# A change to a kernel

A Trainium2 kernel in raw Bass. Each change is traced through the code before it is run; then its result is given, and at the end why.

## The inputs

From the reference program:

~~~python
kernel_name = 'mk_adj_preln_d1_adj_512_c38185'
_drawn_inputs = setup_inputs
def setup_inputs(seed: int = 0):
    np.random.seed(seed)
    _w = jnp.asarray
    def _rec_inputs():
        import jax
        import jax.numpy as jnp
        _gk = jax.random.key(seed)
        x = -0.0005963 + 1.001 * jax.random.normal(jax.random.fold_in(_gk, 1), (6144, 512), jnp.float32)
        _w = (1.0 + jnp.arange(6144, dtype=jnp.float32)) ** -0.5
        _w = _w / _w.mean()
        _pij = jnp.clip(0.000651042 * _w[:, None] * _w[None, :], 0.0, 1.0)
        _a = jax.random.uniform(jax.random.fold_in(_gk, 2), (6144, 6144)) < _pij
        adj = _a.astype(jnp.int32)
        return x, adj
    x, adj = _rec_inputs()
    def _L0_gnn_setup():
        import jax, jax.numpy as jnp
        import numpy as np
        N = 6144
        IN_FEATS = 512
        OUT_FEATS = 64
        NHEADS = 8
        ALPHA = 0.2
        NEG_BIG = -9000000000000000.0
        key = jax.random.key(seed)
        k_x, k_adj, k_w, k_a1, k_a2 = jax.random.split(key, 5)
        x = jax.random.normal(k_x, (N, IN_FEATS), dtype=jnp.float32)
        adj = jax.random.randint(k_adj, (N, N), 0, 2, dtype=jnp.int32)
        gain = 1.414
        bw = gain * np.sqrt(6.0 / (IN_FEATS + OUT_FEATS))
        W = jax.random.uniform(k_w, (NHEADS, IN_FEATS, OUT_FEATS), jnp.float32, -bw, bw)
        ba = gain * np.sqrt(6.0 / (OUT_FEATS + 1))
        a1 = jax.random.uniform(k_a1, (NHEADS, OUT_FEATS), jnp.float32, -ba, ba)
        a2 = jax.random.uniform(k_a2, (NHEADS, OUT_FEATS), jnp.float32, -ba, ba)
        return {'x': x, 'adj': adj, 'W': W, 'a1': a1, 'a2': a2}
    _L0_gnn_all = _L0_gnn_setup()
    _L0_gnn_in = {k: v for k, v in _L0_gnn_all.items() if k in ('W', 'a1', 'a2', )}
    del _L0_gnn_all
    return {
        "x": x,
        "adj": adj,
        "L0_gnn_W": _L0_gnn_in["W"],
        "L0_gnn_a1": _L0_gnn_in["a1"],
        "L0_gnn_a2": _L0_gnn_in["a2"],
    }
def setup_inputs(seed=0):
    import zlib
    import numpy as np
    out = dict(_drawn_inputs(seed))
    spreads = {}
    factors = {}
    for name, (base, spread) in spreads.items():
        noise = np.random.default_rng([zlib.crc32(name.encode()), seed]).standard_normal(out[name].shape)
        drawn = base * np.exp(spread * noise) if base else spread * noise
        out[name] = jnp.asarray(drawn.astype(out[name].dtype))
    for name, factor in factors.items():
        out[name] = (out[name] * factor).astype(out[name].dtype)
    return out
~~~

## The kernel

This version passes the check below. Parts that the changes do not touch are left out, as marked.

~~~python
# ... lines 1 to 3 stand in the diff
F32 = mybir.dt.float32
BF16 = mybir.dt.bfloat16
I32 = mybir.dt.int32
ALU = mybir.AluOpType
ACT = mybir.ActivationFunctionType
AX = mybir.AxisListType
P = 128
N = 6144
D = 512
H = 8
F = 64
HF = H * F
TILES = N // P
KC = D // P
# ... lines 18 to 21 left out
FLAG_SPREAD = 60.0
STEP = 1 << 14
INFO = 2 + 2 * H
GROUP = 1024
# ... lines 26 to 32 stand in the diff
    marks = sorted(marks)
    kept = [0]
    for m in marks[1:]:
        if m - kept[-1] >= narrowest:
# ... lines 37 to 43 stand in the diff
        self.tile, self.lo, self.hi, self.slots = tile, lo, hi, slots
        self.direct, self.rest = blocks
        self.segments = [s for s in segments if lo <= s[0] < hi]
        self.kind, self.place, self.first, self.last = kind, place, first, last
# ... lines 48 to 52 left out
def make_visits():
    visits = []
    eighths = [128 * round(N * (k / 8) ** 2 / 128) for k in range(9)]
    fine = cuts(96, eighths)
# ... lines 57 to 63 stand in the diff
        visits.append(Visit(t, 0, N, middle, 24, edge_blocks(t), "B", t, True, True))
    wide = even_shares(4)
    for t in range(12, TILES):
        visits.append(Visit(t, 0, N, wide, 16, edge_blocks(t), "C", t - 12, True, True))
    return visits
VISITS = make_visits()
V = len(VISITS)
# ... lines 71 to 77 stand in the diff
class Unit:
    def __init__(self, parts, group):
        v = VISITS[parts[0]]
        self.parts, self.group, self.tile, self.kind, self.slots = parts, group, v.tile, v.kind, v.slots
        self.direct, self.rest, self.first, self.last = v.direct, v.rest, v.first, v.last
# ... lines 83 to 85 left out
def make_units():
    units, v, group = [], 0, 0
    while v < len(VISITS):
        a = VISITS[v]
        b = VISITS[v + 1] if v + 1 < len(VISITS) else a
# ... lines 91 to 100 left out
RESTS = max(u.rests for u in UNITS)
def broadcast_rows(ap, rows=P):
    return bass.AP(tensor=ap.tensor, offset=ap.offset, ap=[[0, rows]] + list(ap.ap))
def S1(sb):
    return sb["s12"][:, 0]
def S2(sb):
# ... lines 107 to 127 stand in the diff
        product = ctx.enter_context(nc.sbuf_tensor("product", [P, 2, 2, H, F], F32))
        w_loaded, a_loaded, ones_set = (ctx.enter_context(nc.semaphore(n)) for n in ("w_loaded", "a_loaded", "ones_set"))
        product_done, folded = (ctx.enter_context(nc.semaphore(n)) for n in ("product_done", "folded"))
        block = ctx.enter_context(nc.Block())
        @block.sync
        def _(sp):
            sp.dma_start(sb["x_rows"][:, 0], x[0:P]).then_inc(sb["x_loaded"][0], 16)
            sp.dma_start(a_rows[:, 0], broadcast_rows(a1)).then_inc(a_loaded, 16)
            sp.dma_start(a_rows[:, 1], broadcast_rows(a2)).then_inc(a_loaded, 16)
            for kc in range(KC):
                sp.dma_start(sb["W"][:, kc, :].rearrange("p (h f) -> p h f", h=H),
                             W[:, kc * P:(kc + 1) * P, :].rearrange("h p f -> p h f")).then_inc(w_loaded, 16)
# ... lines 140 to 146 stand in the diff
            pool.wait_ge(ones_set, 1)
            nc.gpsimd.affine_select(out=sb["ident"][:], in_=sb["ones"][:], compare_op=ALU.is_equal, fill=0.0,
# ... lines 149 to 157 stand in the diff
                dve.wait_ge(product_done, kc + 1)
                nc.vector.tensor_reduce(sb["Wa"][:, kc, :], product[:, kc % 2].rearrange("p a h f -> p (a h) f"),
                                        AX.X, ALU.add).then_inc(folded, 1)
            dve.wait_ge(a_loaded, 32)
            for kc in range(KC):
# ... lines 163 to 165 left out
                nc.vector.tensor_tensor(product[:, kc % 2], sb["W"][:, kc, :].rearrange("p (h f) -> p h f", h=H)
                                        .unsqueeze(1).to_broadcast([P, 2, H, F]), a_rows[:], ALU.mult).then_inc(product_done, 1)
# ... lines 168 to 170 left out
def project_and_scan(nc, sb, x, adj, table):
    of_tile = [[v for v in VISITS if v.tile == t] for t in range(TILES)]
    x_rows, adj_rows, x_loaded, adj_loaded = (sb[n] for n in ("x_rows", "adj_rows", "x_loaded", "adj_loaded"))
    HB = 3
    with ExitStack() as ctx:
        def buf(name, shape, dtype=F32):
            return ctx.enter_context(nc.sbuf_tensor(name, shape, dtype))
        def psum(name, shape):
            return ctx.enter_context(nc.psum_tensor(name, shape, F32))
        def sem(name):
            return ctx.enter_context(nc.semaphore(name))
        stats = buf("stats", [P, TILES, 6])
        both, gap = buf("both", [P, TILES, 3]), buf("gap", [P, TILES, 3])
        weight_of_gap, minus_half, eps = buf("weight_of_gap", [P, 1]), buf("minus_half", [P, 1]), buf("eps", [P, 1])
# ... lines 185 to 194 stand in the diff
        stats_done, moment_step, squares_done, std_done = sem("stats_done"), sem("moment_step"), sem("squares_done"), sem("std_done")
# ... lines 196 to 207 stand in the diff
        def _(sp):
            for t in range(TILES):
                if t >= 1:
                    sp.wait_ge(h_copied, t)
                    sp.dma_start(table[(t - 1) * P:t * P], h_rows[:, (t - 1) % HB]).then_inc(stored[(t - 1) % HB], 16)
                if t + XB < TILES:
# ... lines 214 to 222 stand in the diff
                sp.wait_ge(stored[u], 16 * (TILES // HB))
        @block.vector
        def _(dve):
            def moments(t):
                if t < TILES:
                    dve.wait_ge(x_loaded[t % XB], 16 * (t // XB + 1))
                    nc.vector.bn_stats(stats[:, t], x_rows[:, t % XB]).then_inc(stats_done, 1)
            def scale(t):
# ... lines 231 to 248 stand in the diff
                for v in shares:
                    steps = 2 * (v.slots // 8) - 1
# ... lines 251 to 258 stand in the diff
                        dve.wait_ge(cut_step, cut + n)
                    else:
                        dve.wait_ge(cands_ready, t)
                    if n % 2 == 0:
                        nc.vector.max(best, part).then_inc(cut_step, 1)
                    else:
                        nc.vector.match_replace(part, best, part, 0.0).then_inc(cut_step, 1)
                    return
            def steps_of(t):
# ... lines 268 to 284 stand in the diff
                cut = 0
                for which, v in enumerate(shares):
                    steps, u = 2 * (v.slots // 8) - 1, which % 2
                    width = 8 * len(v.segments)
                    dve.wait_ge(segments_done, ends[which])
                    begin, end = ends[which], ends[min(which + 1, len(shares) - 1)]
                    for n in range(steps):
                        r = n // 2
                        best = found[:, u, 8 * r:8 * r + 8]
                        if n:
                            dve.wait_ge(crowd_step, cut)
                        if n % 2 == 0:
                            nc.vector.max(best, cands[:, u, 0:width]).then_inc(crowd_step, 1)
                        else:
                            nc.vector.match_replace(cands[:, u, 0:width], best, cands[:, u, 0:width], -1.0).then_inc(crowd_step, 1)
# ... lines 300 to 303 left out
                    nc.vector.tensor_scalar(sb["info" + v.kind][:, v.place, 0:v.slots], found[:, u, 0:v.slots],
                                            -float(STEP), 0.0, ALU.add, ALU.max).then_inc(crowd_done, 1)
                    if which == 0:
                        moments(2)
                        scale(1)
            moments(0)
            moments(1)
# ... lines 311 to 341 stand in the diff
                    act.wait_ge(squares_done, t + 1)
                    nc.scalar.activation(std[:, t:t + 1], squares[:, t:t + 1], ACT.Sqrt, bias=eps[:], scale=1.0 / D).then_inc(std_done, 1)
            def norm(t):
                if t < TILES:
# ... lines 346 to 348 left out
                    nc.scalar.activation(normed[:, t % 2], x_rows[:, t % XB], ACT.Relu, bias=shift[:, t:t + 1],
                                         scale=rstd[:, t:t + 1]).then_inc(norm_done, 1)
# ... lines 351 to 364 left out
            deviation(0)
            norm(0)
            deviation(1)
# ... lines 368 to 378 stand in the diff
            def turn(t):
                if t < TILES:
                    pe.wait_ge(norm_done, t + 1)
# ... lines 382 to 400 left out
        def _(pool):
            nc.gpsimd.memset(weight_of_gap[:], D / 4.0).then_inc(consts_set, 1)
# ... lines 403 to 406 left out
            def spread(t):
# ... lines 408 to 410 left out
                nc.gpsimd.tensor_tensor(both[:, t], stats[:, t, 0:3], stats[:, t, 3:6], ALU.add).then_inc(moment_step, 1)
                nc.gpsimd.tensor_tensor(gap[:, t, 0:1], stats[:, t, 4:5], stats[:, t, 1:2], ALU.subtract).then_inc(moment_step, 1)
                pool.wait_ge(moment_step, 4 * t + 2)
                nc.gpsimd.tensor_tensor(gap[:, t, 1:2], gap[:, t, 0:1], gap[:, t, 0:1], ALU.mult).then_inc(moment_step, 1)
                pool.wait_ge(moment_step, 4 * t + 3)
                nc.gpsimd.tensor_tensor(gap[:, t, 2:3], gap[:, t, 1:2], weight_of_gap[:], ALU.mult).then_inc(moment_step, 1)
                pool.wait_ge(moment_step, 4 * t + 4)
                nc.gpsimd.tensor_tensor(squares[:, t:t + 1], both[:, t, 2:3], gap[:, t, 2:3], ALU.add).then_inc(squares_done, 1)
            def offset(t):
# ... lines 420 to 422 left out
                nc.gpsimd.tensor_tensor(scaled[:, t:t + 1], both[:, t, 1:2], rstd[:, t:t + 1], ALU.mult).then_inc(scaled_done, 1)
                pool.wait_ge(scaled_done, t + 1)
                nc.gpsimd.tensor_tensor(shift[:, t:t + 1], scaled[:, t:t + 1], minus_half[:], ALU.mult).then_inc(shift_done, 1)
            def add_up(t):
                pool.wait_ge(h_copied, t + 1)
# ... lines 428 to 459 stand in the diff
            for t in range(TILES):
                offset(t + 1)
                spread(t + 2)
# ... lines 463 to 469 stand in the diff
        def buf(name, shape, dtype=F32):
            return ctx.enter_context(nc.sbuf_tensor(name, shape, dtype))
        def sem(name):
            return ctx.enter_context(nc.semaphore(name))
        used = {kind: buf("used" + kind, [P, COUNT[kind], SLOTS[kind]]) for kind in "ABC"}
# ... lines 475 to 481 stand in the diff
        raw, bound = buf("raw", [P, TILES, H]), sb["bound"]
        flags, worst = buf("flags", [P, TILES + V + H]), buf("worst", [P, 1])
        mean_row, flag_f = buf("mean_row", [1, 2, TABLE]), buf("flag_f", [1, 1])
# ... lines 485 to 488 left out
        made, step, summed, stored = sem("made"), sem("step"), sem("summed"), sem("mean_stored")
        degrees_ready, extremes_ready = sem("degrees_ready"), sem("extremes_ready")
        worst_ready, mean_ready, filled = sem("worst_ready"), sem("mean_ready"), sem("filled")
# ... lines 492 to 501 left out
        def _(pool):
# ... lines 503 to 505 left out
            for v0, v1 in runs(lambda v: v.direct):
                ins = nc.gpsimd.memset(taken[:, v0:v1], float(VISITS[v0].direct))
            ins.then_inc(filled, 1)
            nc.gpsimd.affine_select(out=earlier[:], in_=sb["ones"][:], compare_op=ALU.is_gt, fill=0.0,
# ... lines 510 to 512 left out
        def _(dve):
            n = [0]
            def did(ins):
                n[0] += 1
                ins.then_inc(step, 1)
            def settle():
                dve.wait_ge(step, n[0])
            for kind in "ABC":
# ... lines 521 to 533 stand in the diff
            did(nc.vector.tensor_copy(in_slots[:, 2:TILES], degree[:, 10:V]))
            settle()
            did(nc.vector.tensor_scalar(listed[:], listed[:], 0.0, None, ALU.max))
            settle()
            dve.sem_inc(degrees_ready, 1)
            for v0, v1 in runs(lambda v: (v.kind, v.direct)):
                w = VISITS[v0]
                did(nc.vector.tensor_scalar(falling[:, v0:v1, 0:w.direct], sb["info" + w.kind][:, w.place:w.place + v1 - v0, 0:w.direct],
                                            -1.0, float(N + 1), ALU.mult, ALU.add))
            did(nc.vector.tensor_scalar(empty[:, 0:1], in_slots[:, 0:1], 0.0, None, ALU.is_equal))
            did(nc.vector.tensor_scalar(empty[:, 8:9], in_slots[:, 1:2], 0.0, None, ALU.is_equal))
            did(nc.vector.tensor_scalar(empty[:, 10:V], in_slots[:, 2:TILES], 0.0, None, ALU.is_equal))
# ... lines 546 to 574 left out
            for kind in "ABC":
                f, c, s = FIRST[kind], COUNT[kind], SLOTS[kind]
                info = sb["info" + kind]
                did(nc.vector.tensor_tensor(info[:, :, s:s + 1], psA[:, f:f + c].unsqueeze(2), taken[:, f:f + c].unsqueeze(2),
                                            ALU.subtract))
                did(nc.vector.tensor_copy(info[:, :, s + 1:s + 2], row_no[:].unsqueeze(2).to_broadcast([P, c, 1])))
                shares = {"A": [(0, 8, 0, 1)], "B": [(0, 2, 1, 1), (2, 12, 2, 10)], "C": [(0, 36, 12, 36)]}[kind]
                for p0, p1, t0, nt in shares:
                    for src, o in ((S1(sb), 2), (bound, 2 + H)):
                        part = src[:, t0:t0 + nt]
# ... lines 585 to 593 stand in the diff
            settle()
            did(nc.vector.tensor_reduce(worst[:], flags[:], AX.X, ALU.max))
            settle()
            dve.sem_inc(worst_ready, 1)
            dve.wait_ge(summed, 4)
            did(nc.vector.tensor_scalar(mean_row[:, 0, 0:HF], psC[0:1, 0:HF], 1.0 / N, None, ALU.mult))
            did(nc.vector.tensor_copy(mean_row[:, 0, HF:TABLE], bound8[0:1, 0:H]))
            did(nc.vector.memset(mean_row[:, 1, HF:TABLE], NEG_BIG))
# ... lines 602 to 604 left out
            did(nc.vector.tensor_scalar(flag_f[:], psA[0:1, 0:1], 0.0, None, ALU.is_gt))
# ... lines 606 to 608 left out
        def _(pe):
# ... lines 610 to 614 left out
            nc.tensor.matmul(psB[:, 0:V], sb["ones"][:], listed[:], start=True, stop=True).then_inc(summed, 1)
            pe.wait_ge(extremes_ready, 1)
            nc.tensor.matmul(psD[:, 0:2 * H], sb["ones"][0:H, :], ext[:], start=True, stop=True).then_inc(summed, 1)
            nc.tensor.matmul(psC[:, 0:HF], sb["ones"][:], sb["node_sum"][:], start=True, stop=True).then_inc(summed, 1)
            pe.wait_ge(worst_ready, 1)
            nc.tensor.matmul(psA[0:1, 0:1], worst[:], sb["ones"][:, 0:1], start=True, stop=True).then_inc(summed, 1)
        @block.sync
        def _(sp):
            sp.wait_ge(mean_ready, 1)
            sp.dma_start(table[N:N + 2].rearrange("(o r) d -> o r d", o=1), mean_row[:]).then_inc(stored, 16)
            sp.wait_ge(stored, 16)
def attend_edges(nc, sb, x, table, out):
    AHEAD, TURNS = 3, 4
    with ExitStack() as ctx:
        def buf(name, shape, dtype=F32):
            return ctx.enter_context(nc.sbuf_tensor(name, shape, dtype))
        def psum(name, shape):
            return ctx.enter_context(nc.psum_tensor(name, shape, F32))
        def sem(name):
            return ctx.enter_context(nc.semaphore(name))
# ... lines 635 to 638 left out
        slot, key = buf("slot", [P, RESTS]), buf("key", [P, RESTS])
# ... lines 640 to 649 left out
        gathered = [sem(f"gathered{u}") for u in range(AHEAD)]
        x_loaded, stored = ([sem(f"{n}{u}") for u in range(2)] for n in ("xe_loaded", "out_stored"))
        made = sem("counted")
        squared, owners, looked_up, facts_done = sem("squared"), sem("owners"), sem("looked_up"), sem("facts_done")
        front_step, columns, added_s, leaky, shifted = sem("front_step"), sem("columns"), sem("added_s"), sem("leaky"), sem("shifted")
        turned, weights, weighted, summed = sem("turned"), sem("weights"), sem("weighted"), sem("rows_summed")
        weights_kept = sem("weights_kept")
        below_done, agg_done, grown_done, finished = sem("below_done"), sem("agg_done"), sem("grown_done"), sem("finished")
        recips, kept_done = sem("recips"), sem("kept_done")
# ... lines 659 to 677 left out
        def _(pool):
# ... lines 679 to 695 left out
        def _(sp):
# ... lines 697 to 711 left out
        def _(act):
# ... lines 713 to 729 left out
            def grow(g):
                w = GROUPED[g]
                act.wait_ge(agg_done, g + 1)
                nc.scalar.activation(below[:, 0:w.n], agg[:, g % 2, 0:w.n], ACT.Relu, scale=-1.0).then_inc(below_done, 1)
                act.wait_ge(below_done, g + 1)
                nc.scalar.activation(grown[:, g % 2, 0:w.n], below[:, 0:w.n], ACT.Exp, scale=-1.0).then_inc(grown_done, 1)
# ... lines 736 to 755 left out
        def _(dve):
# ... lines 757 to 768 left out
            def front(u):
# ... lines 770 to 776 left out
                nc.vector.tensor_tensor(slot[:, 0:q].rearrange("p (a r) -> p a r", a=w.n),
                                        list_no[:, 0:w.rest].unsqueeze(1).to_broadcast([P, w.n, w.rest]),
                                        rows[:, :, s].rearrange("p (a r) -> p a r", a=w.n), ALU.subtract).then_inc(front_step, 1)
                dve.wait_ge(front_step, 4 * u + 1)
                nc.vector.tensor_tensor(pick, edge_no[:, 0:s].unsqueeze(1).to_broadcast([P, q, s]),
                                        slot[:, 0:q].unsqueeze(2).to_broadcast([P, q, s]), ALU.is_equal).then_inc(front_step, 1)
                dve.wait_ge(front_step, 4 * u + 2)
                nc.vector.tensor_tensor(pick, pick, rows[:, :, 0:s], ALU.mult).then_inc(front_step, 1)
                dve.wait_ge(front_step, 4 * u + 3)
                nc.vector.tensor_reduce(key[:, 0:q], pick, AX.X, ALU.add).then_inc(front_step, 1)
# ... lines 787 to 789 left out
                nc.vector.tensor_scalar(column[:, u % AHEAD, 0:q], key[:, 0:q], -1.0, float(N + 1), ALU.mult, ALU.add).then_inc(columns, 1)
# ... lines 791 to 801 left out
            def score_edges(u):
# ... lines 803 to 806 left out
                nc.vector.tensor_tensor(by_part(score[:, 0, 0:d], w), by_part(nodes[:, k, 0:d, HF:TABLE], w), of_parts(S1(sb), w),
                                        ALU.add).then_inc(added_s, 1)
                nc.vector.tensor_tensor(score[:, 0, d:b], nodes[:, k, d:b, HF:TABLE], rows[:, :, s + 2:s + 2 + H],
                                        ALU.add).then_inc(added_s, 1)
                dve.wait_ge(added_s, 2 * u + 2)
                nc.vector.scalar_tensor_tensor(score[:, 1, 0:b], score[:, 0, 0:b], ALPHA, score[:, 0, 0:b],
                                               ALU.mult, ALU.max).then_inc(leaky, 1)
# ... lines 814 to 816 left out
                nc.vector.tensor_tensor(by_part(score[:, 2, 0:d], w), by_part(score[:, 1, 0:d], w), of_parts(sb["bound"], w),
                                        ALU.subtract).then_inc(shifted, 1)
                nc.vector.tensor_tensor(score[:, 2, d:b], score[:, 1, d:b], rows[:, :, s + 2 + H:s + INFO],
                                        ALU.subtract).then_inc(shifted, 1)
            def weigh(u):
# ... lines 822 to 825 left out
                for lo, hi in ((0, w.directs), (w.directs, w.blocks)):
                    nc.vector.tensor_tensor(by_head(weighted_h, u % 2, lo, hi), by_head(nodes, u % AHEAD, lo, hi),
                                            psW[:, lo:hi].unsqueeze(3).to_broadcast([P, hi - lo, H, F]),
                                            ALU.mult).then_inc(weighted, 1)
            def normalise(g):
# ... lines 831 to 837 left out
                nc.vector.tensor_tensor(by_head(agg, o, 0, w.n), by_head(psO, o, 0, w.n),
                                        recip[:, 0:w.n * H].rearrange("p (a h) -> p a h", h=H).unsqueeze(3).to_broadcast([P, w.n, H, F]),
                                        ALU.mult).then_inc(agg_done, 1)
                dve.wait_ge(agg_done, g + 1)
                dve.wait_ge(x_loaded[o], 16 * (g // 2 + 1))
                nc.vector.scalar_tensor_tensor(kept[:, o, 0:w.n], agg[:, o, 0:w.n], 0.0, x_part[:, o, 0:w.n],
                                               ALU.max, ALU.add).then_inc(kept_done, 1)
            def finish(g):
# ... lines 846 to 850 left out
                nc.vector.scalar_tensor_tensor(result[:, o, 0:w.n], grown[:, o, 0:w.n], -1.0, kept[:, o, 0:w.n],
                                               ALU.add, ALU.add).then_inc(finished, 1)
# ... lines 853 to 873 left out
        def _(pe):
# ... lines 875 to 912 left out
def lay_out_s2(nc, sb, s2_rows):
    BATCH = 4
    with ExitStack() as ctx:
# ... lines 916 to 924 left out
        def _(pe):
# ... lines 926 to 932 left out
        def _(dve):
# ... lines 934 to 937 left out
        def _(act):
# ... lines 939 to 942 left out
        def _(sp):
# ... lines 944 to 948 left out
        def _(pool):
# ... lines 950 to 953 left out
def dense_attention(nc, sb, x, adj, table, s2_rows, out):
# ... lines 955 to 957 left out
    with ExitStack() as ctx:
        s2b = ctx.enter_context(nc.sbuf_tensor([P, PAIR, N], F32))
        h_pair = ctx.enter_context(nc.sbuf_tensor([P, TILES, PAIR * F], F32))
        adj_rows = ctx.enter_context(nc.sbuf_tensor([P, N], I32))
# ... lines 962 to 965 left out
        rowsum = ctx.enter_context(nc.sbuf_tensor([P, PAIR], F32))
# ... lines 967 to 972 left out
        sem = lambda name: ctx.enter_context(nc.semaphore(name))
        pair_loaded, adj_loaded, x_loaded = sem("pair_loaded"), sem("adj_loaded"), sem("x_loaded")
        barred_done, scores_done = sem("barred_done"), sem("scores_done")
        max_part, max_done = sem("max_part"), sem("max_done")
        leaky_done, probs_done = sem("leaky_done"), sem("probs_done")
        transposed, probsT_done, summed_bank = sem("transposed"), sem("probsT_done"), sem("summed_bank")
        fin_part, fin_neg, fin_exp, fin_done = sem("fin_part"), sem("fin_neg"), sem("fin_exp"), sem("fin_done")
        stored = sem("stored")
# ... lines 981 to 983 left out
        def _(sp):
            sp.sem_inc(stored, 16)
            with sp.Fori(0, PAIRS) as g:
# ... lines 987 to 991 left out
                with sp.Fori(0, TILES) as t:
                    step = g * TILES + t
                    sp.wait_ge(barred_done, step + 1)
                    sp.dma_start(adj_rows[:], adjt[bass.ds(t, 1)][0]).then_inc(adj_loaded, 16)
# ... lines 996 to 1003 left out
        def _(dve):
            for ahead in (fin_done, barred_done, scores_done, fin_neg):
                dve.sem_inc(ahead, 1)
            with dve.Fori(0, PAIRS) as g:
                with dve.Fori(0, TILES) as t:
                    step = g * TILES + t
                    dve.wait_ge(pair_loaded, 48 * g + 48)
                    dve.wait_ge(adj_loaded, 16 * step + 16)
                    dve.wait_ge(scores_done, 2 * step + 1)
                    nc.vector.tensor_scalar(barred[:], adj_rows[:], 0.0, NEG_BIG, ALU.is_le, ALU.mult).then_inc(barred_done, 1)
                    dve.wait_ge(barred_done, step + 2)
                    dve.wait_ge(summed_bank, 2 * BANKS * step + 1)
                    for u in range(PAIR):
                        s1 = S1(sb)[:, bass.ds(t, 1), bass.ds(g * PAIR + u, 1)].rearrange("p a b -> p (a b)")
                        nc.vector.scalar_tensor_tensor(probs[:, u], barred[:], s1, s2b[:, u], ALU.add, ALU.add).then_inc(scores_done, 1)
                        dve.wait_ge(scores_done, 2 * step + u + 2)
                        nc.vector.scalar_tensor_tensor(probs[:, u], probs[:, u], ALPHA, probs[:, u],
                                                       ALU.mult, ALU.max).then_inc(leaky_done, 1)
                        dve.wait_ge(leaky_done, 2 * step + u + 1)
                        nc.vector.tensor_reduce(small[:, u, 0:1], probs[:, u], AX.X, ALU.max).then_inc(max_part, 1)
                        dve.wait_ge(max_part, 2 * step + u + 1)
                        nc.vector.tensor_scalar(rowmax[:, u:u + 1], small[:, u, 0:1], -1.0, None, ALU.mult).then_inc(max_done, 1)
# ... lines 1026 to 1037 left out
                    for u in range(PAIR):
                        nc.vector.tensor_scalar(fin[:, 0, u * F:(u + 1) * F], psO[:, u, 0:F], recip[:, u:u + 1], None,
                                                ALU.mult).then_inc(fin_part, 1)
# ... lines 1041 to 1043 left out
                    nc.vector.scalar_tensor_tensor(fin[:, 3], fin[:, 0], 0.0, x_part[:], ALU.max, ALU.add).then_inc(fin_neg, 1)
                    dve.wait_ge(fin_neg, 2 * step + 3)
                    dve.wait_ge(fin_exp, step + 1)
                    nc.vector.scalar_tensor_tensor(fin[:, 3], fin[:, 2], -1.0, fin[:, 3], ALU.add, ALU.add).then_inc(fin_done, 1)
        @block.scalar
        def _(act):
            with act.Fori(0, PAIRS) as g:
                with act.Fori(0, TILES) as t:
                    step = g * TILES + t
                    for u in range(PAIR):
                        act.wait_ge(max_done, 2 * step + u + 1)
                        nc.scalar.activation(probs[:, u], probs[:, u], ACT.Exp, bias=rowmax[:, u:u + 1],
                                             accum_out=rowsum[:, u:u + 1]).then_inc(probs_done, 1)
# ... lines 1057 to 1059 left out
        def _(pe):
# ... lines 1061 to 1090 left out
def build(nc, x, adj, W, a1, a2, out):
    table = nc.dram_tensor("table", (N + 2, TABLE), F32).ap()
    s2_rows = nc.dram_tensor("s2_rows", (H, N), F32).ap()
    with ExitStack() as ctx:
        def buf(name, shape, dtype=F32):
            return ctx.enter_context(nc.sbuf_tensor(name, shape, dtype))
        sb = {name: buf(name, shape) for name, shape in (("ident", [P, P]), ("ones", [P, P]),
                                                         ("s12", [P, 2, TILES, H]))}
        sb["flag"] = buf("flag", [1, 1], I32)
        with ExitStack() as edges:
            def tmp(name, shape, dtype=F32):
# ... lines 1102 to 1108 stand in the diff
            tmp("bound", [P, TILES, H])
# ... lines 1110 to 1120 stand in the diff
                project_and_scan(nc, sb, x, adj, table)
            plan(nc, sb, table)
            attend_edges(nc, sb, x, table, out)
        flag = nc.values_load(sb["flag"][0:1, 0:1], min_val=0, max_val=1, skip_runtime_bounds_check_because="a comparison wrote it")
        with nc.If(flag > 0):
            lay_out_s2(nc, sb, s2_rows)
            dense_attention(nc, sb, x, adj, table, s2_rows, out)
_INS = ['x', 'adj', 'L0_gnn_W', 'L0_gnn_a1', 'L0_gnn_a2']
_OUTS = [((6144, 512), 'float32')]
def kernel(**inputs):
    import numpy as _np
    import concourse.bacc as _bacc
# ... lines 1133 to 1147 left out
~~~

## The check

Each version is built for the chip and then run in the instruction-level simulator with its race detector on. The run must end, and the outputs must be finite and agree with the reference within bounds. A version can fail by a data race, a semaphore race, a deadlock, NaN or inf, wrong values, a read of memory that it has not written, or a refusal by the build. The simulator fills memory that was never written with NaN and refuses most reads of bytes that still belong to an earlier tile.

## Change 1, to the kernel above

~~~diff
--- before.py
+++ after.py
@@ -1,3 +1,4 @@
+import math
 import concourse.bass as bass
 from concourse import mybir
 from contextlib import ExitStack
@@ -26,7 +27,8 @@
 GROUPS = N // GROUP
 XB = 4
 AB = 3
-SENTINELS = 8
+PACK = 4
+WORDS = N // PACK
 def cuts(shares, inside=(), narrowest=8):
     marks = {0, N} | set(range(0, N, 512)) | set(inside)
     marks |= {narrowest * round(N * (k / shares) ** 2 / narrowest) for k in range(1, shares)}
@@ -37,7 +39,9 @@
             kept.append(m)
     return list(zip(kept[:-1], kept[1:]))
 def even_shares(shares):
-    marks = [N * k * k // (shares * shares) for k in range(shares + 1)]
+    def edges(w):
+        return sum(math.sqrt(b * WORDS + w) - math.sqrt(b * WORDS) for b in range(PACK))
+    marks = [0] + [min(range(WORDS + 1), key=lambda w: abs(edges(w) - edges(WORDS) * k / shares)) for k in range(1, shares)] + [WORDS]
     return list(zip(marks[:-1], marks[1:]))
 class Visit:
     def __init__(self, tile, lo, hi, segments, slots, blocks, kind, place, first, last):
@@ -57,7 +61,7 @@
     for k in range(8):
         visits.append(Visit(0, eighths[k], eighths[k + 1], fine, 40, (1, 3), "A", k, k == 0, k == 7))
     half = even_shares(16)
-    for k, (lo, hi) in enumerate(((0, 1536), (1536, N))):
+    for k, (lo, hi) in enumerate(((0, WORDS), (WORDS, N))):
         visits.append(Visit(1, lo, hi, half, 24, (4, 3), "B", k, k == 0, k == 1))
     middle = even_shares(8)
     for t in range(2, 12):
@@ -71,7 +75,7 @@
 SLOTS = {"A": 40, "B": 24, "C": 16}
 COUNT = {"A": 8, "B": 12, "C": 36}
 FIRST = {"A": 0, "B": 8, "C": 20}
-SEGMENTS = max(len(v.segments) for v in VISITS)
+SEGMENTS = max(len(v.segments) for v in VISITS if v.tile == 0)
 LAYOUTS = {1: even_shares(16), 2: even_shares(8), 12: even_shares(4)}
 DIRECT = max(v.direct for v in VISITS)
 WIDEST = 10
@@ -107,21 +111,6 @@
     return sb["s12"][:, 1]
 def layout_of(t):
     return max(k for k in LAYOUTS if k <= t)
-def placed(t):
-    return [(lo + SENTINELS * s, hi + SENTINELS * s) for s, (lo, hi) in enumerate(LAYOUTS[layout_of(t)])]
-def width_of(t):
-    return N + SENTINELS * len(LAYOUTS[layout_of(t)]) if t else N
-def load_adj(sp, sb, adj, t):
-    u = t % AB
-    if t == 0:
-        sp.dma_start(sb["adj_rows"][:, u, 0:N], adj[0:P]).then_inc(sb["adj_loaded"][u], 16)
-        return
-    for (lo, hi), (a, b) in zip(LAYOUTS[layout_of(t)], placed(t)):
-        sp.dma_start(sb["adj_rows"][:, u, a:b], adj[t * P:(t + 1) * P, lo:hi]).then_inc(sb["adj_loaded"][u], 16)
-def adj_landed(t):
-    return 16 * sum(len(LAYOUTS[layout_of(s)]) if s else 1 for s in range(t % AB, t + 1, AB))
-def fresh_layout(t):
-    return t >= 1 and (t < AB or t == AB or layout_of(t - AB) != layout_of(t))
 def setup(nc, sb, x, adj, W, a1, a2):
     with ExitStack() as ctx:
         a_rows = ctx.enter_context(nc.sbuf_tensor("a_rows", [P, 2, H, F], F32))
@@ -140,7 +129,7 @@
             for u in range(1, XB):
                 sp.dma_start(sb["x_rows"][:, u], x[u * P:(u + 1) * P]).then_inc(sb["x_loaded"][u], 16)
             for t in range(AB):
-                load_adj(sp, sb, adj, t)
+                sp.dma_start(sb["adj_rows"][:, t], adj[t * P:(t + 1) * P]).then_inc(sb["adj_loaded"][t], 16)
         @block.gpsimd
         def _(pool):
             nc.gpsimd.memset(sb["ones"][:], 1.0).then_inc(ones_set, 1)
@@ -149,9 +138,9 @@
                                     base=0, pattern=[[-1, P]], channel_multiplier=1)
             nc.gpsimd.iota(sb["digits"][:], [[-1, N]], base=N + 1, channel_multiplier=0, allow_small_or_imprecise_dtypes=True)
             for t, segments in LAYOUTS.items():
-                for s, (lo, hi) in enumerate(segments):
-                    nc.gpsimd.memset(sb["lens"][t][:, 8 * s:8 * s + 8], float(hi - lo))
-                    nc.gpsimd.memset(sb["bases"][t][:, 8 * s:8 * s + 8], float(N + 1 - lo))
+                for b in range(PACK):
+                    for n, (lo, hi) in enumerate(segments):
+                        nc.gpsimd.memset(sb["bases"][t][:, b, 8 * n:8 * n + 8], float(N + 1 - lo - b * WORDS))
         @block.vector
         def _(dve):
             def fold(kc):
@@ -185,10 +174,12 @@
         squares, std, rstd, scaled, shift = (buf(n, [P, TILES]) for n in ("squares", "std", "rstd", "scaled", "shift"))
         normed, normedT, h_rows = buf("normed", [P, 2, D]), buf("normedT", [P, 2, KC, P]), buf("h_rows", [P, HB, TABLE])
         keys = buf("keys", [P, N])
-        positive = buf("positive", [P, N + 16 * SENTINELS], BF16)
-        places = buf("places", [P, 2, 128], mybir.dt.uint32)
-        place, inside, falling = (buf(n, [P, 2, 128]) for n in ("place", "inside", "falling"))
-        cands = buf("cands", [P, 2, SEGMENTS * 8])
+        packed = buf("packed", [P, 2, WORDS], I32)
+        best = buf("best_words", [P, 2, 128])
+        places, found_words = buf("places", [P, 2, 128], mybir.dt.uint32), buf("found_words", [P, 2, 128], I32)
+        place = buf("place", [P, 2, 128])
+        there, falling = buf("there", [P, PACK * 128]), buf("falling", [P, PACK * 128])
+        cands = buf("cands", [P, 2, PACK * 128])
         found = buf("found", [P, 2, max(SLOTS.values())])
         psT, psH, psS = psum("psT", [P, 2, KC, P]), psum("psH", [P, 2, HF]), psum("psS", [P, 2, 512])
         stored = [sem(f"stored{u}") for u in range(HB)]
@@ -196,12 +187,10 @@
         rstd_done, scaled_done, shift_done, norm_done = sem("rstd_done"), sem("scaled_done"), sem("shift_done"), sem("norm_done")
         transposed, normedT_done, projected = sem("transposed"), sem("normedT_done"), sem("projected")
         h_copied, added, consts_set = sem("h_copied"), sem("added"), sem("consts_set")
-        sentinels_set, searched, checked = sem("sentinels_set"), sem("searched"), sem("checked")
+        keyed, best_found, searched, checked = sem("keyed"), sem("best_found"), sem("searched"), sem("checked")
         tested, cands_ready, cut_step = sem("tested"), sem("cands_ready"), sem("cut_step")
         segments_done, crowd_step, crowd_done = sem("segments_done"), sem("crowd_step"), sem("crowd_done")
         block = ctx.enter_context(nc.Block())
-        def sentinel_writes(t):
-            return sum(fresh_layout(s) for s in range(1, t + 1))
         def cut_count(t):
             return sum(2 * (v.slots // 8) - 1 for v in VISITS if 1 <= v.tile < t)
         @block.sync
@@ -214,9 +203,10 @@
                     sp.wait_ge(norm_done, t + 1)
                     sp.dma_start(x_rows[:, t % XB], x[(t + XB) * P:(t + XB + 1) * P]).then_inc(x_loaded[t % XB], 16)
                 if t + AB < TILES:
-                    sp.wait_ge(searched, t + 1)
+                    if t == 0:
+                        sp.wait_ge(keyed, 1)
                     sp.wait_ge(checked, t + 1)
-                    load_adj(sp, sb, adj, t + AB)
+                    sp.dma_start(adj_rows[:, t % AB], adj[(t + AB) * P:(t + AB + 1) * P]).then_inc(adj_loaded[t % AB], 16)
             sp.wait_ge(h_copied, TILES)
             sp.dma_start(table[(TILES - 1) * P:TILES * P], h_rows[:, (TILES - 1) % HB]).then_inc(stored[(TILES - 1) % HB], 16)
             for u in range(HB):
@@ -231,18 +221,20 @@
                 if t < TILES:
                     dve.wait_ge(std_done, t + 1)
                     nc.vector.reciprocal(rstd[:, t:t + 1], std[:, t:t + 1]).then_inc(rstd_done, 1)
-            def search(t, lo, hi):
-                u, where = t % AB, placed(t)
-                if lo == 0:
-                    dve.wait_ge(adj_loaded[u], adj_landed(t))
-                    dve.wait_ge(sentinels_set, sentinel_writes(t))
-                    if t >= 3:
-                        dve.wait_ge(cands_ready, t - 2)
-                for s in range(lo, hi):
-                    a, b = where[s]
-                    ins = nc.vector.max_index(places[:, t % 2, 8 * s:8 * s + 8], sb["ones"][:, 0:8],
-                                              adj_rows[:, u, a:b + SENTINELS])
-                if hi == len(where):
+            def segments_of(t):
+                return LAYOUTS[layout_of(t)]
+            def greatest(t):
+                dve.wait_ge(checked, t + 1)
+                if t >= 3:
+                    dve.wait_ge(cands_ready, t - 2)
+                for n, (lo, hi) in enumerate(segments_of(t)):
+                    ins = nc.vector.max(best[:, t % 2, 8 * n:8 * n + 8], packed[:, t % 2, lo:hi])
+                ins.then_inc(best_found, 1)
+            def search(t, n):
+                lo, hi = segments_of(t)[n]
+                dve.wait_ge(best_found, t)
+                ins = nc.vector.max_index(places[:, t % 2, 8 * n:8 * n + 8], best[:, t % 2, 8 * n:8 * n + 8], packed[:, t % 2, lo:hi])
+                if n == len(segments_of(t)) - 1:
                     ins.then_inc(searched, 1)
             def rank(t, n):
                 shares, cut = of_tile[t], cut_count(t)
@@ -251,8 +243,7 @@
                     if n >= steps:
                         n, cut = n - steps, cut + steps
                         continue
-                    first = 8 * next(s for s, seg in enumerate(LAYOUTS[layout_of(t)]) if seg[0] == v.lo)
-                    part = cands[:, t % 2, first:first + 8 * len(v.segments)]
+                    part = cands[:, t % 2, v.lo // WORDS * 8 * len(segments_of(t)):v.hi // WORDS * 8 * len(segments_of(t))]
                     r = n // 2
                     best = sb["info" + v.kind][:, v.place, 8 * r:8 * r + 8]
                     if n:
@@ -268,17 +259,17 @@
                 return sum(2 * (v.slots // 8) - 1 for v in of_tile[t])
             def crowded():
                 shares = of_tile[0]
-                dve.wait_ge(adj_loaded[0], adj_landed(0))
+                dve.wait_ge(adj_loaded[0], 16)
                 for g in range(GROUPS):
                     cols = slice(g * GROUP, (g + 1) * GROUP)
                     ins = nc.vector.scalar_tensor_tensor(keys[:, cols], adj_rows[:, 0, cols], float(STEP), sb["digits"][:, cols],
                                                          ALU.mult, ALU.add)
-                ins.then_inc(searched, 1)
+                ins.then_inc(keyed, 1)
                 searches = [(which, j, lo, hi) for which, v in enumerate(shares) for j, (lo, hi) in enumerate(v.segments)]
                 ends = [sum(len(v.segments) for v in shares[:which + 1]) for which in range(len(shares))]
                 def longest(n):
                     which, j, lo, hi = searches[n]
-                    dve.wait_ge(searched, 1)
+                    dve.wait_ge(keyed, 1)
                     nc.vector.max(cands[:, which % 2, 8 * j:8 * j + 8], keys[:, lo:hi]).then_inc(segments_done, 1)
                 for n in range(ends[0]):
                     longest(n)
@@ -311,31 +302,33 @@
             scale(0)
             crowded()
             for t in range(1, TILES):
-                segments = len(LAYOUTS[layout_of(t)])
+                segments = len(segments_of(t))
                 moments(t + 2)
-                search(t, 0, segments // 2)
                 scale(t + 1)
+                greatest(t)
                 done, left = 0, steps_of(t - 1) if t > 1 else 0
-                for s in range(segments // 2, segments):
-                    search(t, s, s + 1)
-                    upto = left * (s + 1 - segments // 2) // (segments - segments // 2)
-                    for n in range(done, upto):
-                        rank(t - 1, n)
+                for n in range(segments):
+                    search(t, n)
+                    upto = left * (n + 1) // segments
+                    for m in range(done, upto):
+                        rank(t - 1, m)
                     done = upto
             for n in range(steps_of(TILES - 1)):
                 rank(TILES - 1, n)
         @block.scalar
         def _(act):
-            def check(t, half):
-                u, w = t % AB, width_of(t)
-                if half == 0:
-                    act.wait_ge(adj_loaded[u], adj_landed(t))
-                    act.wait_ge(sentinels_set, sentinel_writes(t))
-                    if t >= 1:
-                        act.wait_ge(checked, t)
-                cols = slice(0, w // 2) if half == 0 else slice(w // 2, w)
-                ins = nc.scalar.activation(positive[:, cols], adj_rows[:, u, cols], ACT.Relu, accum_out=sb["sums"][:, t, half:half + 1])
-                if half:
+            def pack(t, b):
+                u = t % AB
+                if b == 0:
+                    act.wait_ge(adj_loaded[u], 16 * (t // AB + 1))
+                    if t >= 3:
+                        act.wait_ge(searched, t - 2)
+                    if t == 2:
+                        act.wait_ge(checked, 1)
+                into = packed[:, t % 2].bitcast(mybir.dt.uint8).rearrange("p (w b) -> p b w", b=PACK)[:, b]
+                ins = nc.scalar.activation(into, adj_rows[:, u, b * WORDS:(b + 1) * WORDS], ACT.Relu, scale=4.0 if b == 0 else 1.0,
+                                           accum_out=sb["sums"][:, t, b:b + 1])
+                if b == PACK - 1:
                     ins.then_inc(checked, 1)
             def deviation(t):
                 if t < TILES:
@@ -368,11 +361,13 @@
             for t in range(TILES):
                 turned(t)
                 norm(t + 1)
-                check(t, 0)
+                pack(t, 0)
+                pack(t, 1)
                 if t >= 1:
                     h_out(t - 1)
                 deviation(t + 2)
-                check(t, 1)
+                pack(t, 2)
+                pack(t, 3)
             h_out(TILES - 1)
         @block.tensor
         def _(pe):
@@ -428,32 +423,25 @@
                 if t >= 1:
                     pool.wait_ge(added, t)
                 nc.gpsimd.tensor_tensor(sb["node_sum"][:], sb["node_sum"][:], h_rows[:, t % HB, 0:HF], ALU.add).then_inc(added, 1)
-            def sentinels(t):
-                if t < TILES and fresh_layout(t):
-                    if t >= AB:
-                        pool.wait_ge(searched, t - AB + 1)
-                        pool.wait_ge(checked, t - AB + 1)
-                    for _, b in placed(t):
-                        ins = nc.gpsimd.memset(adj_rows[:, t % AB, b:b + SENTINELS], 1)
-                    ins.then_inc(sentinels_set, 1)
             def candidates(t):
                 u, k = t % 2, layout_of(t)
                 w = 8 * len(LAYOUTS[k])
-                pool.wait_ge(searched, t + 1)
+                pool.wait_ge(searched, t)
                 if t >= 3:
                     pool.wait_ge(cut_step, cut_count(t - 1))
-                nc.gpsimd.tensor_copy(place[:, u, 0:w], places[:, u, 0:w]).then_inc(tested, 1)
-                pool.wait_ge(tested, 4 * t - 3)
-                nc.gpsimd.tensor_tensor(inside[:, u, 0:w], sb["lens"][k][:], place[:, u, 0:w], ALU.subtract).then_inc(tested, 1)
-                nc.gpsimd.tensor_tensor(falling[:, u, 0:w], sb["bases"][k][:], place[:, u, 0:w], ALU.subtract).then_inc(tested, 1)
-                pool.wait_ge(tested, 4 * t - 1)
-                nc.gpsimd.tensor_scalar(inside[:, u, 0:w], inside[:, u, 0:w], 0.0, None, ALU.is_gt).then_inc(tested, 1)
-                pool.wait_ge(tested, 4 * t)
                 if t <= 2:
                     pool.wait_ge(crowd_done, 8)
-                nc.gpsimd.tensor_tensor(cands[:, u, 0:w], inside[:, u, 0:w], falling[:, u, 0:w], ALU.mult).then_inc(cands_ready, 1)
-            for t in range(1, AB):
-                sentinels(t)
+                def by_byte(array):
+                    return array[:, 0:PACK * w].rearrange("p (b w) -> p b w", b=PACK)
+                nc.gpsimd.tensor_copy(found_words[:, u, 0:w], best[:, u, 0:w]).then_inc(tested, 1)
+                nc.gpsimd.tensor_copy(place[:, u, 0:w], places[:, u, 0:w]).then_inc(tested, 1)
+                pool.wait_ge(tested, 4 * t - 2)
+                nc.gpsimd.tensor_scalar(by_byte(there), found_words[:, u, 0:w].bitcast(mybir.dt.uint8).rearrange("p (w b) -> p b w", b=PACK),
+                                        0.0, None, ALU.is_gt).then_inc(tested, 1)
+                nc.gpsimd.tensor_tensor(by_byte(falling), sb["bases"][k][:], place[:, u, 0:w].unsqueeze(1).to_broadcast([P, PACK, w]),
+                                        ALU.subtract).then_inc(tested, 1)
+                pool.wait_ge(tested, 4 * t)
+                nc.gpsimd.tensor_tensor(cands[:, u, 0:PACK * w], there[:, 0:PACK * w], falling[:, 0:PACK * w], ALU.mult).then_inc(cands_ready, 1)
             spread(0)
             offset(0)
             spread(1)
@@ -463,7 +451,6 @@
                 if t >= 1:
                     add_up(t - 1)
                     candidates(t)
-                sentinels(t + AB)
             add_up(TILES - 1)
 def plan(nc, sb, table):
     with ExitStack() as ctx:
@@ -475,7 +462,7 @@
         degree, half = buf("degree", [P, V]), buf("half", [P, V])
         taken, listed, empty = buf("taken", [P, V]), buf("listed", [P, V]), buf("empty", [P, V])
         falling = buf("falling_col", [P, V, DIRECT])
-        in_slots, in_rows = buf("in_slots", [P, TILES]), buf("in_rows", [P, TILES])
+        in_slots, last_rows, in_rows = (buf(n, [P, TILES]) for n in ("in_slots", "last_rows", "in_rows"))
         earlier, row_no = buf("earlier", [P, P]), buf("row_no", [P, 1])
         most, hi_lo, ext = buf("most", [P, 2 * H]), buf("hi_lo", [H, 2]), buf("ext", [H, 2 * H])
         bound8, spread = buf("bound8", [P, 2 * H]), buf("spread", [P, H])
@@ -521,13 +508,14 @@
                 did(nc.vector.tensor_scalar(used[kind][:], sb["info" + kind][:, :, 0:SLOTS[kind]], 0.0, None, ALU.is_gt))
             did(nc.vector.tensor_reduce(most[:, 0:H], S2(sb).rearrange("p t h -> p h t"), AX.X, ALU.max))
             did(nc.vector.tensor_reduce(most[:, H:2 * H], S2(sb).rearrange("p t h -> p h t"), AX.X, ALU.min))
-            did(nc.vector.tensor_reduce(in_rows[:], sb["sums"][:], AX.X, ALU.add))
+            did(nc.vector.tensor_reduce(last_rows[:], sb["sums"][:, :, 1:PACK], AX.X, ALU.add))
             settle()
             for kind in "ABC":
                 f, c = FIRST[kind], COUNT[kind]
                 did(nc.vector.tensor_reduce(degree[:, f:f + c], used[kind][:], AX.X, ALU.add))
             settle()
             dve.wait_ge(filled, 1)
+            did(nc.vector.scalar_tensor_tensor(in_rows[:], sb["sums"][:, :, 0], 0.25, last_rows[:], ALU.mult, ALU.add))
             did(nc.vector.tensor_tensor(listed[:], degree[:], taken[:], ALU.subtract))
             did(nc.vector.tensor_reduce(in_slots[:, 0:1], degree[:, 0:8], AX.X, ALU.add))
             did(nc.vector.tensor_reduce(in_slots[:, 1:2], degree[:, 8:10], AX.X, ALU.add))
@@ -585,9 +573,7 @@
                         if nt != p1 - p0:
                             part = part.to_broadcast([P, p1 - p0, H])
                         did(nc.vector.tensor_copy(info[:, p0:p1, s + o:s + o + H], part))
-            for t0, t1 in ((0, 1), (1, 2), (2, 12), (12, TILES)):
-                did(nc.vector.scalar_tensor_tensor(flags[:, t0:t1], in_rows[:, t0:t1], float(N - width_of(t0)), in_slots[:, t0:t1],
-                                                   ALU.add, ALU.not_equal))
+            did(nc.vector.tensor_tensor(flags[:, 0:TILES], in_rows[:], in_slots[:], ALU.not_equal))
             for v0, v1 in runs(lambda v: v.rest):
                 did(nc.vector.tensor_scalar(flags[:, TILES + v0:TILES + v1], psB[:, v0:v1], float(P * VISITS[v0].rest), None, ALU.is_gt))
             did(nc.vector.tensor_scalar(flags[:, TILES + V:], spread[:], FLAG_SPREAD, None, ALU.is_gt))
@@ -1102,7 +1088,7 @@
                 sb[name] = edges.enter_context(nc.sbuf_tensor(name, shape, dtype))
             for kind in "ABC":
                 tmp("info" + kind, [P, COUNT[kind], SLOTS[kind] + INFO])
-            tmp("sums", [P, TILES, 2])
+            tmp("sums", [P, TILES, PACK])
             tmp("neg_centre", [P, V])
             tmp("half_sq", [P, V])
             tmp("node_sum", [P, HF])
@@ -1110,11 +1096,10 @@
             tmp("column", [P, V, DIRECT], mybir.dt.uint32)
             with ExitStack() as scan:
                 for name, shape, dtype in (("W", [P, KC, HF], F32), ("Wa", [P, KC, 2 * H], F32),
-                                           ("x_rows", [P, XB, D], F32), ("adj_rows", [P, AB, N + 16 * SENTINELS], I32),
+                                           ("x_rows", [P, XB, D], F32), ("adj_rows", [P, AB, N], I32),
                                            ("digits", [P, N], F32)):
                     sb[name] = scan.enter_context(nc.sbuf_tensor("sb_" + name, shape, dtype))
-                sb["lens"] = {t: scan.enter_context(nc.sbuf_tensor(f"lens{t}", [P, 8 * len(s)], F32)) for t, s in LAYOUTS.items()}
-                sb["bases"] = {t: scan.enter_context(nc.sbuf_tensor(f"bases{t}", [P, 8 * len(s)], F32)) for t, s in LAYOUTS.items()}
+                sb["bases"] = {t: scan.enter_context(nc.sbuf_tensor(f"bases{t}", [P, PACK, 8 * len(s)], F32)) for t, s in LAYOUTS.items()}
                 sb["x_loaded"] = [scan.enter_context(nc.semaphore(f"x_loaded{u}")) for u in range(XB)]
                 sb["adj_loaded"] = [scan.enter_context(nc.semaphore(f"adj_loaded{u}")) for u in range(AB)]
                 setup(nc, sb, x, adj, W, a1, a2)
~~~

### Trace

1. Hunks in order.
 - `math` imported; `PACK = 4` and `WORDS = 1536` replace `SENTINELS`.
 - `even_shares` now cuts 0..1536 words by expected edges.
 - Tile 1's visits are (0,1536) and (1536,6144); `SEGMENTS` counts tile 0 only.
 - The sentinel helpers go. Adjacency loads become one DMA each, and `bases` becomes [P,4,8n].
 - Buffers: `packed` I32 [P,2,1536], `best`, `found_words`, `place`, `there`, `falling`, wider `cands`. Semaphores: `keyed` and `best_found` come in, `sentinels_set` goes.
 - sp waits on `keyed` once and on `checked`.
 - DVE: `greatest`, `search`, a new `part` slice in `rank`, and a new loop order.
 - ACT: `pack` by byte. Pool: new `candidates`. Plan: `last_rows`, `in_rows`, `flags`. Build: `sums` [P,TILES,4], smaller `adj_rows`, `lens` gone.

2. Layout. For 16 shares, edges(1536) = sqrt(6144) = 78.4, so the first target is 4.9. At w=19, 4.36+0.55 = 4.91, so the first mark is 19. Segments widen after that, so each `max` and `max_index` sees at least 8 words. The 8 and 4 share layouts are wider. Tile 1's second visit has an empty `segments`, because every start is below 1536. Printed uses of `v.segments` are `SEGMENTS` (tile 0) and `crowded` (tile 0), so the empty list has no reader in the printed lines.

3. Are the packed integers exact in VectorE's fp32? Bytes are {0,4}, {0,256}, {0,65536}, {0,2^24}. The Trainium skill's VectorE page calls integers exact only below 2^24. The largest word, 16843012, lies above that, where fp32 spacing is 2. Every possible word is a multiple of 4, so each is representable; the `scale=4.0 if b == 0` provides this. `best` F32 to `found_words` I32 by `tensor_copy` is exact too.

4. Byte views. `packed[:, t % 2].bitcast(uint8).rearrange("p (w b) -> p b w")[:, b]` is [P,1536] at step 4, and partitions stay in dim 0. SBUF has no 4-byte-write rule, and a 1-byte operand may start anywhere. The four writes of a tile touch disjoint bytes. `accum_out` is F32 and receives 4*count for byte 0.

5. `packed` reuse. `pack(0)` fills slot 0 and `pack(1)` slot 1. `pack(2)` refills slot 0 after `act.wait_ge(checked, 1)`; tile 0 is never read from `packed`. `pack(3)` waits `searched` >= 1, which `search(1, 15)` raises. In general `searched` >= t-2 means that slot's last `max_index` is over, and `greatest(t-2)` ran earlier still. For t=47 the wait is 45. No overwrite is unguarded.

6. `adj_rows` reuse. Its readers are `pack` and, for tile 0, `crowded`. sp at t=0 waits `keyed` 1 and `checked` 1, then loads tile 3 into slot 0. At t=1 only `checked` 2 is needed, as DVE no longer reads that buffer. ACT's wait `16 * (t // AB + 1)` gives 16,16,16,32, matching one DMA per load. A new load is issued only after ACT has consumed the preceding full count, so two loads never share one semaphore in flight.

7. `best` and `places`. `greatest(t)` waits `checked` t+1 and, for t>=3, `cands_ready` t-2. Only the last `max` increments; VectorE's queue is strict FIFO, and `search` waits `best_found` t before reading. Pool reads both after `searched` t. The final Pool op of t-2 is issued after `tested` 4(t-2), so its copies are complete before reuse. `best` is reassigned only as a local in `rank` and `crowded`; `greatest`, `search` and `candidates` reach the buffer.

8. Pool counts. Each tile adds 4 to `tested`: two copies (wait 4t-2: t=1 gives 2), then `there` and `falling` (wait 4). `there` and `falling` are single-buffered, so does tile t+1 overwrite them while tile t's multiply reads? Tile t+1's writes wait for `tested` 4t+2, meaning copies queued behind that multiply have completed. GpSimd cores may skew, but each core touches only its own 16 partitions and completion gates on all eight. The `cands` slot waits `cut_count(t-1)`, covering ranks through t-2, and `crowd_done` 8 for t<=2.

9. Values. A found word at index i in segment lo, byte b, is column b*1536+lo+i. `bases` minus place is N+1 minus that column, times `there`. Duplicate words rely on successive matches, as the eight equal ones did in the passing search. Unused zero words get `there` = 0. Tile 1: visit 0 takes 0:128, visit 1 takes 128:512. Tile 2 uses 0:256 and tile 12 uses 0:128, all written.

10. Could more than 8 non-zero words fall in one segment? Row 256 expects about 9.9 edges over 8 segments, 1.2 each; nine or more has chance near 5e-6. Row 1536 expects about 1.0 each over 4. Over all rows the chance is around a percent, and a miss would make `in_rows` differ from `in_slots` and take the dense branch, not drop edges silently.

11. Deadlock. DVE iteration 1: `moments(3)`, `scale(2)`, `greatest(1)` waiting `checked` 2. ACT before `pack(1,3)` needs `norm(2)` (from `scale(2)`) and `deviation(3)` (from `spread(3)`, from `moments(3)`); both precede `greatest`. Pool reaches `spread(3)` before `candidates(1)`. Mid-run, `pack(t)` needs `spread(t+2)`, which follows `candidates(t-1)`, needing only `searched` t-1. `rank(t-1)` in iteration t needs `cands_ready` t-1, available likewise. The last tile ranks after the loop. No cycle.

12. Plan. `last_rows` is written, two `settle()` calls follow, then `in_rows` = sums0*0.25+last. A later `settle()` precedes `flags`. Tile 0 is packed too, so all 48 sums exist.

13. Space. Per partition: about 4,128 fixed, about 15,800 edge buffers, 118,528 scan, 67,180 projection, about 205,600 in all against about 212,800. The `column` width is estimated from an unseen constant. Net growth is 7,168 bytes, leaving about 7 KB.

14. Operands. GpSimd ops touch SBUF only, with matching [P,4,w] shapes. `nc.vector.max` with I32 input and F32 output is new; `max_index` already took I32 data beside F32 keys. The Trainium skill does not say that `max` restricts this.

15. Weighing. No printed line leaves an access unordered or a value inexact. The riskiest access is the byte-strided rewrite of `packed`, closed by `act.wait_ge(searched, t - 2)`; the residual risks are the I32 `max` and duplicate matching. The forecast is a pass.

Verdict before the run: it passes the check (chance of passing: 80 in 100).

### Result

The version passed the check. It also gave the right result on a Trainium2 chip.

## Why change 1 passed

A near version deadlocked:

~~~text
DeadlockException: Deadlock detected!
simulate(): machine quiescent with 25 timeline(s) still parked — deadlock:
  core 0 I-2241: parked on SemWait { wait: SyncWait { sync_type: semaphore, id: 121, ant_name: Some("shift_done"), wait_mode: sem_ge_imm, wait_value: Some(3), wait_reg: None }, receive_overhead_ns: 4 }
  core 0 I-227: parked on SemWait { wait: SyncWait { sync_type: semaphore, id: 126, ant_name: Some("h_copied"), wait_mode: sem_ge_imm, wait_value: Some(1), wait_reg: None }, receive_overhead_ns: 0 }
[cut]
~~~

From that version to this one:

~~~diff
--- before.py
+++ after.py
@@ -305,6 +305,6 @@
                 segments = len(segments_of(t))
                 moments(t + 2)
+                scale(t + 1)
                 greatest(t)
-                scale(t + 1)
                 done, left = 0, steps_of(t - 1) if t > 1 else 0
                 for n in range(segments):
~~~

The easiest place to break was the order of `scale(t + 1)` and `greatest(t)` on the VectorE queue. `greatest(t)` begins with `dve.wait_ge(checked, t + 1)`, so it now waits for ScalarE to pack the tile. On ScalarE, tile 1's packing comes after `norm(2)`, which needs `shift_done` 3. That value comes from Pool's `offset(2)`, which uses `rstd[:, 2:3]`, written by VectorE's `scale(2)`.

The passing version calls `scale(t + 1)` before `greatest(t)`, so no VectorE wait on packing stands in front of the reciprocal that the packing needs. The near version swaps the two lines. There, `greatest(1)` waits for `checked` 2, `pack(1, 3)` stands behind `norm(2)`, and `scale(2)` stands behind `greatest(1)`. The message shows a wait on `shift_done` with `wait_value: Some(3)`, which is that link. The wait on `h_copied` 1 fits as well: ScalarE issues `h_out(0)` after `norm(2)`. The message names no engine, and the VectorE wait is in the part cut off, so the full cycle comes from the code.

The deciding rule comes from the code and the message: a queue stopped at a wait cannot issue the later instruction that would satisfy it.

The trace in hindsight. The forecast was right. Step 11 decided it: it notes that `scale(2)` and `moments(3)` both precede `greatest`, the exact order the near version breaks.

Step 11 also says `candidates(t-1)` is "needing only `searched` t-1". False: from tile 3 on it also waits for `cut_step` at `cut_count(t-2)`, and early tiles wait for `crowd_done` 8. Those ranks end in VectorE iteration t-2, so the conclusion stands.

Step 13 says "Net growth is 7,168 bytes". With `sums` growing by 384 bytes, and with the old `SEGMENTS` at 16, the growth is 7,552. Its total and slack do not depend on that figure.

The pass and the chip run settle the doubts of step 15 for these inputs: `max` on I32 words, and matching of duplicates. Step 13 rested partly on unseen constants.

To carry over. When a change makes one engine wait for work that another engine does late in its own loop, check that everything this work needs from the waiting engine is issued before the wait, starting with the first trip.
